# A change to a kernel

A Trainium2 kernel in Tile. Each change is traced through the code before it is run; then its result is given, and at the end why.

## The inputs

From the reference program:

~~~python
kernel_name = 'mk_prb_d2_jaxref_r4_485b62'
~~~

The reference program's inputs, by name, type and shape:

~~~text
L0_attn_hidden_states: float32 [4, 512, 512]
L0_attn_Wq: float32 [512, 2048]
L0_attn_bq: float32 [2048]
L0_attn_Wcmp: float32 [512, 1]
L0_attn_bcmp: float32 [1]
L0_attn_Wk: float32 [512, 128]
L0_attn_bk: float32 [128]
L0_attn_Wv: float32 [512, 128]
L0_attn_bv: float32 [128]
L0_attn_Wlk: float32 [512, 2048]
L0_attn_blk: float32 [2048]
L0_attn_Wlv: float32 [512, 2048]
L0_attn_blv: float32 [2048]
L0_attn_qn_w: float32 [128]
L0_attn_kn_w: float32 [128]
L0_attn_Wo: float32 [2048, 512]
L0_attn_bo: float32 [512]
L0_ffn_Wr: float32 [512, 8]
L0_ffn_We: float32 [8, 512, 512]
L0_ffn_be: float32 [8, 512]
L1_attn_wq_w: float32 [512, 512]
L1_attn_wq_b: float32 [512]
L1_attn_wk_w: float32 [512, 512]
L1_attn_wk_b: float32 [512]
L1_attn_wv_w: float32 [512, 512]
L1_attn_wv_b: float32 [512]
L1_attn_wo_w: float32 [512, 512]
L1_attn_wo_b: float32 [512]
L1_ffn_router_w: float32 [512, 8]
L1_ffn_router_b: float32 [8]
L1_ffn_expert_w: float32 [8, 512, 512]
L1_ffn_expert_b: float32 [8, 512]
L1_ffn_proj_w: float32 [512, 512]
L1_ffn_proj_b: float32 [512]
L1_ffn_norm_w: float32 [512]
~~~

## The kernel

This version passes the check below.

~~~python
import math
from contextlib import ExitStack
import numpy as np
import concourse.bass as bass
import concourse.tile as tile
from concourse import mybir
from concourse.bass import ds, ts
from concourse.masks import make_identity
from concourse._compat import with_exitstack
F32 = mybir.dt.float32
AF = mybir.ActivationFunctionType
ALU = mybir.AluOpType
AX = mybir.AxisListType
PSUM = bass.MemoryType.PSUM
P = 128
B, S, HID = 4, 512, 512
T = B * S
NT = T // P
TC = S // P
KC = HID // P
NH, D = 16, 128
RATIO = 4
C = S // RATIO
E = 8
NH1, D1 = 16, 32
HG = 2
NEG = -1e30
SCALE0 = 1.0 / math.sqrt(D)
SCALE1 = 1.0 / math.sqrt(D1)
@with_exitstack
def two_layers(ctx: ExitStack, tc: tile.TileContext, a: dict, out: bass.AP):
    nc = tc.nc
    V, G, A, PE = nc.vector, nc.gpsimd, nc.scalar, nc.tensor
    const = ctx.enter_context(tc.tile_pool(name="const", bufs=1))
    keep = ctx.enter_context(tc.tile_pool(name="keep", bufs=1))
    small = ctx.enter_context(tc.tile_pool(name="small", bufs=3))
    ps = ctx.enter_context(tc.tile_pool(name="ps", bufs=2, space=PSUM))
    layer0 = ctx.enter_context(ExitStack())
    const0 = layer0.enter_context(tc.tile_pool(name="const0", bufs=1))
    def psum(tag, name):
        return ps.tile([P, 512], F32, tag=tag, name=name, bufs={"mm": 2, "sc": 3, "tr": 2, "cx": 1}[tag])
    def load_const(name, shape, src):
        t = const0.tile(shape, F32, tag=name, name=name)
        nc.scalar.dma_start(out=t, in_=src)
        return t
    acc = keep.tile([P, NT, HID], F32, tag="acc", name="acc")
    xnT = keep.tile([P, KC, T], F32, tag="xnT", name="xnT")
    x_v = a["x"].rearrange("(n p) h -> p n h", p=P)
    for n in range(NT):
        nc.sync.dma_start(out=acc[:, n, :], in_=x_v[:, n, :])
    ident = const.tile([P, P], F32, tag="ident", name="ident")
    make_identity(nc, ident)
    nhalf = const.tile([P, 8], F32, tag="nhalf", name="nhalf")
    G.memset(nhalf, -0.5)
    ones_row = const.tile([1, P], F32, tag="ones_row", name="ones_row")
    G.memset(ones_row, 1.0)
    wr = load_const("wr", [P, KC, E], a["Wr"])
    wcmp = load_const("wcmp", [P, KC], a["Wcmp"])
    bcmp = load_const("bcmp", [1, 1], a["bcmp"])
    wk = load_const("wk", [P, KC, D], a["Wk"].rearrange("(k p) d -> p k d", p=P))
    wv = load_const("wv", [P, KC, D], a["Wv"].rearrange("(k p) d -> p k d", p=P))
    bkv = const0.tile([P, 2, D], F32, tag="bkv", name="bkv")
    nc.scalar.dma_start(out=bkv[:, 0, :], in_=a["bk"].partition_broadcast(P))
    nc.scalar.dma_start(out=bkv[:, 1, :], in_=a["bv"].partition_broadcast(P))
    eidx = const.tile([P, E], F32, tag="eidx", name="eidx")
    nc.scalar.dma_start(out=eidx, in_=a["c_eidx"])
    cmask = load_const("cmask", [P, TC, C], a["c_cmask"])
    lmask = load_const("lmask", [P, 2, P], a["c_lmask"])
    cos = load_const("cos", [P, TC + 1, D], a["c_cos"])
    sin = load_const("sin", [P, TC + 1, D // 2], a["c_sin"])
    nw = const0.tile([P, 2, D], F32, tag="nw", name="nw")
    nc.scalar.dma_start(out=nw[:, 0, :], in_=a["qn_w"].partition_broadcast(P))
    nc.scalar.dma_start(out=nw[:, 1, :], in_=a["kn_w"].partition_broadcast(P))
    beo = const0.tile([E + 1, HID], F32, tag="beo", name="beo")
    nc.scalar.dma_start(out=beo[0:E, :], in_=a["be"])
    nc.scalar.dma_start(out=beo[E : E + 1, :], in_=a["bo"].unsqueeze(0))
    t1 = const0.tile([P, TC + 1, 2, D], F32, tag="t1", name="t1")
    t2 = const0.tile([P, TC + 1, 2, D // 2], F32, tag="t2", name="t2")
    for w in range(2):
        G.tensor_tensor(
            t1[:, :, w, :], cos, nw[:, w, :].unsqueeze(1).to_broadcast([P, TC + 1, D]), ALU.mult
        )
        for half, other in ((0, 1), (1, 0)):
            G.tensor_tensor(
                t2[:, :, w, ts(half, 32)],
                sin[:, :, ts(half, 32)],
                nw[:, w, ts(other, 32)].unsqueeze(1).to_broadcast([P, TC + 1, 32]),
                ALU.mult,
            )
    def rsqrt(out_, in_, mul, add, n):
        G.tensor_scalar(out_, in_, mul, add, ALU.mult, ALU.add)
        G.tensor_tensor(out_, out_, nhalf[:, 0:n], ALU.pow)
    def layernorm(n, pool, stats):
        st = small.tile([P, 6], F32, tag="st", name=f"st_{n}")
        V.bn_stats(st, acc[:, n, :])
        V.bn_aggr(stats[:, n, :], st)
        rsqrt(stats[:, n, 1:2], stats[:, n, 1:2], 1.0, 1e-5, 1)
        xn = pool.tile([P, HID], F32, tag="xn", name=f"xn_{n}")
        V.tensor_scalar(xn, acc[:, n, :], stats[:, n, 0:1], stats[:, n, 1:2], ALU.subtract, ALU.mult)
        tr = psum("tr", f"trx_{n}")
        for k in range(KC):
            PE.transpose(tr[:, ts(k, P)], xn[:, ts(k, P)], ident)
        A.copy(xnT[:, :, ts(n, P)], tr.rearrange("p (k t) -> p k t", k=KC))
    def route(w_sb, bias, gates, pool, name):
        lp = psum("mm", f"lp_{name}")
        for n in range(NT):
            for k in range(KC):
                PE.matmul(
                    lp[:, ts(n, E)], lhsT=xnT[:, k, ts(n, P)], rhs=w_sb[:, k, :],
                    start=(k == 0), stop=(k == KC - 1),
                )
        lp3 = lp[:, 0 : NT * E].rearrange("p (n e) -> p n e", e=E)
        full = [P, NT, E]
        lg = pool.tile(full, F32, tag="lg", name=f"lg_{name}")
        if bias is None:
            V.tensor_copy(lg, lp3)
        else:
            V.tensor_tensor(lg, lp3, bias.unsqueeze(1).to_broadcast(full), ALU.add)
        m, oh = [], []
        for i in range(2):
            mi = pool.tile([P, NT], F32, tag=f"m{i}", name=f"m{i}_{name}")
            V.tensor_reduce(mi, lg, AX.X, ALU.max)
            key = pool.tile(full, F32, tag="key", name=f"key{i}_{name}")
            V.tensor_tensor(key, lg, mi.unsqueeze(2).to_broadcast(full), ALU.is_equal)
            V.tensor_tensor(key, key, eidx.unsqueeze(1).to_broadcast(full), ALU.mult)
            km = pool.tile([P, NT], F32, tag="km", name=f"km{i}_{name}")
            V.tensor_reduce(km, key, AX.X, ALU.max)
            o = pool.tile(full, F32, tag=f"oh{i}", name=f"oh{i}_{name}")
            V.tensor_tensor(o, key, km.unsqueeze(2).to_broadcast(full), ALU.is_equal)
            if i == 0:
                V.scalar_tensor_tensor(
                    lg.rearrange("p n e -> p (n e)"), o.rearrange("p n e -> p (n e)"), -3e38,
                    lg.rearrange("p n e -> p (n e)"), ALU.mult, ALU.add,
                )
            m.append(mi)
            oh.append(o)
        e2 = pool.tile([P, NT], F32, tag="e2", name=f"e2_{name}")
        V.tensor_tensor(e2, m[1], m[0], ALU.subtract)
        A.activation(e2, e2, AF.Exp)
        g1 = pool.tile([P, NT], F32, tag="g1", name=f"g1_{name}")
        V.tensor_scalar(g1, e2, 1.0, None, ALU.add)
        V.reciprocal(g1, g1)
        V.tensor_tensor(e2, e2, g1, ALU.mult)
        V.tensor_tensor(oh[0], oh[0], g1.unsqueeze(2).to_broadcast(full), ALU.mult)
        V.tensor_tensor(oh[1], oh[1], e2.unsqueeze(2).to_broadcast(full), ALU.mult)
        V.tensor_tensor(gates, oh[0], oh[1], ALU.add)
    stats0 = const0.tile([P, NT, 2], F32, tag="stats", name="stats0")
    ckT = const0.tile([P, B, C], F32, tag="ckT", name="ckT")
    cv = const0.tile([P, B, D], F32, tag="cv", name="cv")
    wpool = layer0.enter_context(tc.tile_pool(name="wattn", bufs=2))
    def load_group(g):
        cols = slice(g * HG * D, (g + 1) * HG * D)
        ws, bs = [], []
        bqk = wpool.tile([P, 2, HG * D], F32, tag="bqk", name=f"bqk_{g}")
        bvg = wpool.tile([P, HG * D], F32, tag="bvg", name=f"bvg_{g}")
        for i, nm in enumerate(("Wq", "Wlk", "Wlv")):
            w = wpool.tile([P, KC, HG * D], F32, tag=nm, name=f"{nm}_{g}")
            nc.sync.dma_start(out=w, in_=a[nm][:, cols].rearrange("(k p) c -> p k c", p=P))
            ws.append(w)
            bsrc = a[("bq", "blk", "blv")[i]][cols].partition_broadcast(P)
            nc.sync.dma_start(out=bqk[:, i, :] if i < 2 else bvg, in_=bsrc)
        wo = wpool.tile([P, HG, HID], F32, tag="Wo", name=f"Wo_{g}")
        nc.sync.dma_start(out=wo, in_=a["Wo"][cols, :].rearrange("(h p) c -> p h c", p=P))
        return ws, bqk, bvg, wo
    groups = {0: load_group(0)}
    def rope(qb, tt1, tt2, n, inner, pool, name):
        sq = pool.tile([P, n, D], F32, tag="sq", name=f"sq_{name}")
        A.activation(sq, qb, AF.Square)
        ss = small.tile([P, n], F32, tag="ss", name=f"ss_{name}")
        V.tensor_reduce(ss, sq, AX.X, ALU.add)
        rsqrt(ss, ss, 1.0 / D, 1e-6, n)
        r1 = pool.tile([P, n, D], F32, tag="r1", name=f"r1_{name}")
        r2 = pool.tile([P, n, D // 2], F32, tag="r2", name=f"r2_{name}")
        G.tensor_tensor(inner(r1), inner(qb), tt1, ALU.mult)
        V.tensor_tensor(inner(r2[:, :, 0:32]), inner(qb[:, :, 32:64]), tt2[0], ALU.mult)
        V.tensor_tensor(inner(r2[:, :, 32:64]), inner(qb[:, :, 0:32]), tt2[1], ALU.mult)
        V.tensor_tensor(r1[:, :, 0:64], r1[:, :, 0:64], r2, ALU.add)
        G.tensor_tensor(r1, r1, ss.unsqueeze(2).to_broadcast([P, n, D]), ALU.mult)
        return r1
    def compress(b, pool):
        wps = psum("sc", f"wps_{b}")
        for k in range(KC):
            PE.matmul(wps[0:1, :], lhsT=wcmp[:, k : k + 1], rhs=xnT[:, k, ts(b, S)],
                      start=(k == 0), stop=(k == KC - 1))
        w1 = pool.tile([1, C, RATIO], F32, tag="w1", name=f"w1_{b}")
        V.tensor_scalar(w1, wps[0:1, :].rearrange("p (c r) -> p c r", r=RATIO), bcmp[:, 0:1], None, ALU.add)
        mx = pool.tile([1, C], F32, tag="wmx", name=f"wmx_{b}")
        V.tensor_reduce(mx, w1, AX.X, ALU.max)
        full = [1, C, RATIO]
        V.tensor_tensor(w1, w1, mx.unsqueeze(2).to_broadcast(full), ALU.subtract)
        A.activation(w1, w1, AF.Exp)
        V.tensor_reduce(mx, w1, AX.X, ALU.add)
        V.reciprocal(mx, mx)
        V.tensor_tensor(w1, w1, mx.unsqueeze(2).to_broadcast(full), ALU.mult)
        wB = psum("sc", f"wB_{b}")
        PE.matmul(wB, lhsT=ones_row, rhs=w1.rearrange("p c r -> p (c r)"), start=True, stop=True)
        entT = pool.tile([P, KC, C], F32, tag="entT", name=f"entT_{b}")
        for k in range(KC):
            prod = pool.tile([P, C, RATIO], F32, tag="prod", name=f"prod_{b}_{k}")
            V.tensor_tensor(prod.rearrange("p c r -> p (c r)"), xnT[:, k, ts(b, S)], wB, ALU.mult)
            V.tensor_reduce(entT[:, k, :], prod, AX.X, ALU.add)
        kv = psum("sc", f"kv_{b}")
        for i, w in enumerate((wk, wv)):
            for k in range(KC):
                PE.matmul(kv[:, ts(i, D)], lhsT=entT[:, k, :], rhs=w[:, k, :],
                          start=(k == 0), stop=(k == KC - 1))
        V.tensor_tensor(cv[:, b, :], kv[:, ts(1, D)], bkv[:, 1, :], ALU.add)
        ck = pool.tile([P, 1, D], F32, tag="ck", name=f"ck_{b}")
        V.tensor_tensor(ck[:, 0, :], kv[:, ts(0, D)], bkv[:, 0, :], ALU.add)
        r = rope(ck, t1[:, TC, 1:2, :], (t2[:, TC, 1:2, 0:32], t2[:, TC, 1:2, 32:64]), 1,
                 lambda t: t, pool, f"ck_{b}")
        tr = psum("tr", f"trck_{b}")
        PE.transpose(tr[:, 0:C], r[:, 0, :], ident)
        A.copy(ckT[:, b, :], tr[:, 0:C])
    with tc.tile_pool(name="ffn0", bufs=2) as fp:
        def load_expert(e):
            w = fp.tile([P, KC, HID], F32, tag="we", name=f"we_{e}", bufs=3)
            nc.sync.dma_start(out=w, in_=a["We"][e].rearrange("(k p) f -> p k f", p=P))
            return w
        we = {0: load_expert(0), 1: load_expert(1)}
        for n in range(NT):
            layernorm(n, fp, stats0)
        gates = fp.tile([P, NT, E + 1], F32, tag="gates", name="gates0", bufs=1)
        V.memset(gates[:, :, E : E + 1], 1.0)
        route(wr, None, gates[:, :, 0:E], fp, "r0")
        for n in range(NT):
            gt = psum("sc", f"gt_{n}")
            PE.matmul(gt[0 : E + 1, 0:P], lhsT=gates[:, n, :], rhs=ident, start=True, stop=True)
            gT = fp.tile([E + 1, P], F32, tag="gT", name=f"gT_{n}")
            A.copy(gT, gt[0 : E + 1, 0:P])
            bp = psum("mm", f"bp_{n}")
            PE.matmul(bp, lhsT=gT, rhs=beo, start=True, stop=True)
            V.tensor_tensor(acc[:, n, :], acc[:, n, :], bp, ALU.add)
        for e in range(E):
            if e + 2 < E:
                we[e + 2] = load_expert(e + 2)
            w = we.pop(e)
            for n in range(NT):
                hp = psum("mm" if n % 2 else "sc", f"hp_{e}_{n}")
                for k in range(KC):
                    PE.matmul(hp, lhsT=xnT[:, k, ts(n, P)], rhs=w[:, k, :],
                              start=(k == 0), stop=(k == KC - 1))
                V.scalar_tensor_tensor(acc[:, n, :], hp, gates[:, n, e : e + 1], acc[:, n, :],
                                       ALU.mult, ALU.add)
            if e < B:
                compress(e, fp)
    with tc.tile_pool(name="qkv", bufs=2) as qp, tc.tile_pool(name="att0", bufs=2) as wk0:
        def project(g, b):
            (w_q, w_k, w_v), bqk, bvg, _ = groups[g]
            qkT = qp.tile([P, 2 * HG, S], F32, tag="qkT", name=f"qkT_{g}_{b}")
            lv = qp.tile([P, TC, HG * D], F32, tag="lv", name=f"lv_{g}_{b}")
            todo = []
            def piece(t):
                nm = f"{g}_{b}_{t}"
                cols = ds(b * S + t * P, P)
                pq = psum("mm", f"pq_{nm}")
                for i, w in enumerate((w_q, w_k)):
                    for k in range(KC):
                        PE.matmul(pq[:, ts(i, HG * D)], lhsT=xnT[:, k, cols], rhs=w[:, k, :],
                                  start=(k == 0), stop=(k == KC - 1))
                qb = wk0.tile([P, 2 * HG, D], F32, tag="qb", name=f"qb_{nm}")
                V.tensor_tensor(qb.rearrange("p h d -> p (h d)"), pq,
                                bqk.rearrange("p w c -> p (w c)"), ALU.add)
                pv = psum("mm", f"pv_{nm}")
                for k in range(KC):
                    PE.matmul(pv[:, 0 : HG * D], lhsT=xnT[:, k, cols], rhs=w_v[:, k, :],
                              start=(k == 0), stop=(k == KC - 1))
                V.tensor_tensor(lv[:, t, :], pv[:, 0 : HG * D], bvg, ALU.add)
                r = rope(
                    qb, t1[:, t].unsqueeze(2).to_broadcast([P, 2, HG, D]),
                    [t2[:, t, :, ts(i, 32)].unsqueeze(2).to_broadcast([P, 2, HG, 32]) for i in range(2)],
                    2 * HG, lambda x: x.rearrange("p (w h) d -> p w h d", w=2), wk0, nm,
                )
                def back():
                    tr = psum("tr", f"trq_{nm}")
                    for h in range(2 * HG):
                        PE.transpose(tr[:, ts(h, P)], r[:, h, :], ident)
                    A.copy(qkT[:, :, ts(t, P)], tr.rearrange("p (h t) -> p h t", h=2 * HG))
                return back
            return qkT, lv, piece
        def scores(g, b, h, qkT):
            nm = f"{g}_{b}_{h}"
            sp = psum("sc", f"sp_{nm}")
            for t in range(TC):
                PE.matmul(sp[:, ts(t, C)], lhsT=qkT[:, h, ts(t, P)], rhs=ckT[:, b, :],
                          start=True, stop=True)
            s = wk0.tile([P, TC, C], F32, tag="s", name=f"s_{nm}")
            V.tensor_tensor(s, sp.rearrange("p (t c) -> p t c", c=C), cmask, ALU.add)
            lps = [psum("sc", f"lp{i}_{nm}") for i in range(2)]
            for t in range(TC):
                lo = P if t == 0 else 0
                first = max(t - 1, 0)
                PE.matmul(lps[t // 2][:, ds((t % 2) * 256 + lo, 256 - lo)], lhsT=qkT[:, h, ts(t, P)],
                          rhs=qkT[:, HG + h, first * P : (t + 1) * P], start=True, stop=True)
            lm = small.tile([P, 2, TC], F32, tag="lm", name=f"lm_{nm}")
            l = wk0.tile([P, TC, 2 * P], F32, tag="l", name=f"l_{nm}")
            for t in range(TC):
                lo = P if t == 0 else 0
                V.tensor_tensor_reduce(
                    l[:, t, lo:], lps[t // 2][:, ds((t % 2) * 256 + lo, 256 - lo)],
                    lmask.rearrange("p w j -> p (w j)")[:, lo:], 1.0, -3e38, ALU.add, ALU.max,
                    lm[:, 1, t : t + 1],
                )
            top = small.tile([P, TC, 8], F32, tag="top", name=f"top_{nm}")
            rep = wk0.tile([P, TC, C], F32, tag="rep", name=f"rep_{nm}")
            for t in range(TC):
                V.max(top[:, t, :], s[:, t, :])
                V.match_replace(rep[:, t, :], top[:, t, :], s[:, t, :], NEG)
            V.tensor_copy(lm[:, 0, :], top[:, :, 0])
            V.tensor_scalar(lm, lm, -SCALE0, 1e20, ALU.mult, ALU.min)
            V.tensor_tensor(rep, s, rep, ALU.not_equal)
            sums = small.tile([P, 2, TC], F32, tag="sums", name=f"sums_{nm}")
            for t in range(TC):
                A.activation(s[:, t, :], s[:, t, :], AF.Exp, bias=lm[:, 0, t : t + 1], scale=SCALE0)
            for t in range(TC):
                lo = P if t == 0 else 0
                A.activation(l[:, t, lo:], l[:, t, lo:], AF.Exp, bias=lm[:, 1, t : t + 1],
                             scale=SCALE0, accum_out=sums[:, 1, t : t + 1])
            G.tensor_tensor(s, s, rep, ALU.mult)
            V.tensor_reduce(sums[:, 0, :], s, AX.X, ALU.add)
            V.tensor_scalar(sums, sums, 1e-9, None, ALU.max)
            V.reciprocal(sums, sums)
            V.tensor_scalar(sums, sums, 0.5, None, ALU.mult)
            G.tensor_tensor(s, s, sums[:, 0, :].unsqueeze(2).to_broadcast([P, TC, C]), ALU.mult)
            for t in range(TC):
                lo = P if t == 0 else 0
                V.tensor_scalar(l[:, t, lo:], l[:, t, lo:], sums[:, 1, t : t + 1], None, ALU.mult)
            return s, l
        def turn(g, b, h, s, l):
            nm = f"{g}_{b}_{h}"
            tr = psum("tr", f"trs_{nm}")
            for t in range(TC):
                PE.transpose(tr[:, ts(t, P)], s[:, t, :], ident)
            sT = wk0.tile([P, S], F32, tag="sT", name=f"sT_{nm}")
            A.copy(sT, tr)
            lT = wk0.tile([P, TC, 2 * P], F32, tag="lT", name=f"lT_{nm}")
            for half in range(2):
                tr = psum("tr", f"trl{half}_{nm}")
                n = 512 if half == 0 else 384
                for t in (2 * half, 2 * half + 1):
                    at = (t % 2) * 256
                    PE.transpose(tr[:, ds(at, P)], l[:, t, P:], ident)
                    if t + 1 < TC:
                        PE.transpose(tr[:, ds(at + P, P)], l[:, t + 1, 0:P], ident)
                dst = lT.rearrange("p t q -> p (t q)")[:, ds(half * 512, n)]
                (A.copy if half else V.tensor_copy)(dst, tr[:, 0:n])
            return sT, lT
        def context(g, b, h, sT, lT, lv, cT):
            cx = psum("cx", f"cx_{g}_{b}_{h}")
            PE.matmul(cx, lhsT=cv[:, b, :], rhs=sT, start=True, stop=False)
            for t in range(TC):
                n = 256 if t + 1 < TC else 128
                PE.matmul(cx[:, ds(t * P, n)], lhsT=lv[:, t, ts(h, D)], rhs=lT[:, t, 0:n],
                          start=False, stop=(t == TC - 1))
            A.copy(cT[:, h, :], cx)
        def output(g, b, cT):
            wo = groups[g][3]
            for t in range(TC):
                op = psum("mm", f"op_{g}_{b}_{t}")
                for h in range(HG):
                    PE.matmul(op, lhsT=cT[:, h, ts(t, P)], rhs=wo[:, h, :],
                              start=(h == 0), stop=(h == HG - 1))
                n = b * TC + t
                V.tensor_tensor(acc[:, n, :], acc[:, n, :], op, ALU.add)
        steps = [(g, b) for g in range(NH // HG) for b in range(B)]
        qkT, lv, piece = project(*steps[0])
        for t in range(TC):
            piece(t)()
        for i, (g, b) in enumerate(steps):
            if b == 0 and g + 1 < NH // HG:
                groups[g + 1] = load_group(g + 1)
            nxt = project(*steps[i + 1]) if i + 1 < len(steps) else None
            cT = qp.tile([P, HG, S], F32, tag="cT", name=f"cT_{g}_{b}")
            w0 = scores(g, b, 0, qkT)
            backs = [nxt[2](0)] if nxt else []
            w1_ = scores(g, b, 1, qkT)
            if nxt:
                backs.append(nxt[2](1))
            t0 = turn(g, b, 0, *w0)
            for f in backs:
                f()
            backs = [nxt[2](2)] if nxt else []
            context(g, b, 0, *t0, lv, cT)
            t1_ = turn(g, b, 1, *w1_)
            if nxt:
                backs.append(nxt[2](3))
            context(g, b, 1, *t1_, lv, cT)
            for f in backs:
                f()
            output(g, b, cT)
            if nxt:
                qkT, lv, piece = nxt
    layer0.close()
    w1p = ctx.enter_context(tc.tile_pool(name="w1", bufs=1))
    rw = w1p.tile([P, KC, E], F32, tag="rw", name="rw")
    nc.scalar.dma_start(out=rw, in_=a["rw"])
    rb = w1p.tile([P, E], F32, tag="rb", name="rb")
    nc.scalar.dma_start(out=rb, in_=a["rb"].partition_broadcast(P))
    eb = w1p.tile([P, E, KC], F32, tag="eb", name="eb")
    nc.scalar.dma_start(out=eb, in_=a["eb"])
    rows = {}
    for nm in ("pb", "nw1", "wo_b", "wv_b"):
        rows[nm] = w1p.tile([P, HID], F32, tag=nm, name=nm)
        nc.scalar.dma_start(out=rows[nm], in_=a[nm].partition_broadcast(P))
    qkb = w1p.tile([P, 2, KC], F32, tag="qkb", name="qkb")
    nc.scalar.dma_start(out=qkb, in_=a["qkb"])
    stats1 = w1p.tile([P, NT, 2], F32, tag="stats1", name="stats1")
    wa = {}
    with tc.tile_pool(name="ffn1", bufs=2) as fp:
        def load_expert1(e):
            w = fp.tile([P, KC, HID], F32, tag="ew", name=f"ew_{e}")
            nc.sync.dma_start(out=w, in_=a["ew"][e].rearrange("(k p) f -> p k f", p=P))
            return w
        ew = {0: load_expert1(0)}
        for n in range(NT):
            layernorm(n, fp, stats1)
        gates = fp.tile([P, NT, E], F32, tag="gates1", name="gates1", bufs=1)
        route(rw, rb, gates, fp, "r1")
        comb = fp.tile([P, KC, T], F32, tag="comb", name="comb", bufs=1)
        for e in range(E):
            if e + 1 < E:
                ew[e + 1] = load_expert1(e + 1)
            if e == 1:
                pw = fp.tile([P, KC, HID], F32, tag="pw", name="pw", bufs=1)
                nc.sync.dma_start(out=pw, in_=a["pw"].rearrange("(k p) f -> p k f", p=P))
            if e == 2:
                for nm in ("wqT", "wkT", "wvT", "woT"):
                    wa[nm] = w1p.tile([P, KC, HID], F32, tag=nm, name=nm)
                    nc.sync.dma_start(out=wa[nm], in_=a[nm].rearrange("(k p) f -> p k f", p=P))
            w = ew.pop(e)
            for b in range(B):
                gp = psum("sc", f"gp_{e}_{b}")
                for t in range(TC):
                    n = b * TC + t
                    PE.matmul(gp[:, ts(t, P)], lhsT=gates[:, n, e : e + 1].to_broadcast([P, P]),
                              rhs=ident, start=True, stop=True)
                gB = fp.tile([P, S], F32, tag="gB", name=f"gB_{e}_{b}")
                A.copy(gB, gp)
                for f in range(KC):
                    hp = psum("mm" if f % 2 else "sc", f"h1_{e}_{b}_{f}")
                    for k in range(KC):
                        PE.matmul(hp, lhsT=w[:, k, ts(f, P)], rhs=xnT[:, k, ts(b, S)],
                                  start=(k == 0), stop=(k == KC - 1))
                    sl = fp.tile([P, S], F32, tag="sl", name=f"sl_{e}_{b}_{f}", bufs=3)
                    A.activation(sl, hp, AF.Silu, bias=eb[:, e, f : f + 1])
                    dst = comb[:, f, ts(b, S)]
                    if e == 0:
                        V.tensor_tensor(dst, sl, gB, ALU.mult)
                    else:
                        V.tensor_tensor(sl, sl, gB, ALU.mult)
                        G.tensor_tensor(dst, dst, sl, ALU.add)
        for n in range(NT):
            y = fp.tile([P, HID], F32, tag="y", name=f"y_{n}")
            V.tensor_scalar(y, acc[:, n, :], stats1[:, n, 0:1], stats1[:, n, 1:2], ALU.subtract, ALU.mult)
            op = psum("mm", f"po_{n}")
            for f in range(KC):
                PE.matmul(op, lhsT=comb[:, f, ts(n, P)], rhs=pw[:, f, :],
                          start=(f == 0), stop=(f == KC - 1))
            G.tensor_tensor(y, y, rows["pb"], ALU.add)
            V.tensor_tensor(y, y, op, ALU.add)
            sq = fp.tile([P, HID], F32, tag="ysq", name=f"ysq_{n}")
            ss = small.tile([P, 1], F32, tag="yss", name=f"yss_{n}")
            A.activation(sq, y, AF.Square, accum_out=ss)
            rsqrt(ss, ss, 1.0 / HID, 1e-6, 1)
            V.scalar_tensor_tensor(y, y, ss[:, 0:1], rows["nw1"], ALU.mult, ALU.mult)
            G.tensor_tensor(y, y, rows["wo_b"], ALU.add)
            V.tensor_tensor(acc[:, n, :], acc[:, n, :], y, ALU.add)
    with tc.tile_pool(name="att1", bufs=2) as ap_:
        out_v = out.rearrange("(n p) h -> n p h", p=P)
        NJ = NH1 * D1 // P
        HJ = P // D1
        def values(b):
            v = ap_.tile([P, TC, HID], F32, tag="v", name=f"v1_{b}")
            for t in range(TC):
                vp = psum("mm", f"vp_{b}_{t}")
                for k in range(KC):
                    PE.matmul(vp, lhsT=xnT[:, k, ds(b * S + t * P, P)], rhs=wa["wvT"][:, k, :],
                              start=(k == 0), stop=(k == KC - 1))
                V.tensor_tensor(v[:, t, :], vp, rows["wv_b"], ALU.add)
            return v
        def queries(b, j):
            qk = ap_.tile([P, 2, S], F32, tag="qk", name=f"qk_{b}_{j}")
            for i, nm in enumerate(("wqT", "wkT")):
                qp_ = psum("mm", f"qp_{b}_{j}_{i}")
                for k in range(KC):
                    PE.matmul(qp_, lhsT=wa[nm][:, k, ts(j, P)], rhs=xnT[:, k, ts(b, S)],
                              start=(k == 0), stop=(k == KC - 1))
                A.activation(qk[:, i, :], qp_, AF.Identity, bias=qkb[:, i, j : j + 1])
            return qk
        def weights(b, j, h, qk):
            nm = f"{b}_{j}_{h}"
            rows_ = ds(h * D1, D1)
            mx = small.tile([P, TC], F32, tag="mx1", name=f"mx1_{nm}")
            sm = small.tile([P, TC], F32, tag="sm1", name=f"sm1_{nm}")
            pr = ap_.tile([P, TC, S], F32, tag="pr", name=f"pr_{nm}")
            for t in range(TC):
                sp = psum("sc", f"s1_{nm}_{t}")
                PE.matmul(sp, lhsT=qk[rows_, 0, ts(t, P)], rhs=qk[rows_, 1, :], start=True, stop=True)
                V.tensor_reduce(mx[:, t : t + 1], sp, AX.X, ALU.max, negate=True)
                V.tensor_scalar(mx[:, t : t + 1], mx[:, t : t + 1], SCALE1, None, ALU.mult)
                A.activation(pr[:, t, :], sp, AF.Exp, bias=mx[:, t : t + 1], scale=SCALE1,
                             accum_out=sm[:, t : t + 1])
            V.reciprocal(sm, sm)
            for t in range(TC):
                V.tensor_scalar(pr[:, t, :], pr[:, t, :], sm[:, t : t + 1], None, ALU.mult)
            return pr
        def attend(b, j, h, pr, v, cx):
            nm = f"{b}_{j}_{h}"
            for kc in range(TC):
                tr = psum("tr", f"trp_{nm}_{kc}")
                for t in range(TC):
                    PE.transpose(tr[:, ts(t, P)], pr[:, t, ts(kc, P)], ident)
                pT = ap_.tile([P, S], F32, tag="pT", name=f"pT_{nm}_{kc}", bufs=4)
                (A.copy if kc % 2 else V.tensor_copy)(pT, tr)
                PE.matmul(cx[ds(h * D1, D1), :], lhsT=v[:, kc, ds(j * P + h * D1, D1)], rhs=pT,
                          start=(kc == 0), stop=(kc == TC - 1))
        units = [(b, j, h) for b in range(B) for j in range(NJ) for h in range(HJ)]
        v, qk, cT, cx, pend = None, None, None, None, None
        def finish(b, j, h, pr, v_):
            nonlocal cT, cx
            if h == 0:
                cx = psum("cx", f"cx1_{b}_{j}")
                if j == 0:
                    cT = ap_.tile([P, NJ, S], F32, tag="cT1", name=f"cT1_{b}")
            attend(b, j, h, pr, v_, cx)
            if h == HJ - 1:
                A.copy(cT[:, j, :], cx)
                if j == NJ - 1:
                    for t in range(TC):
                        n = b * TC + t
                        op = psum("mm", f"o1_{n}")
                        for jj in range(NJ):
                            PE.matmul(op, lhsT=cT[:, jj, ts(t, P)], rhs=wa["woT"][:, jj, :],
                                      start=(jj == 0), stop=(jj == NJ - 1))
                        V.tensor_tensor(acc[:, n, :], acc[:, n, :], op, ALU.add)
                        nc.sync.dma_start(out=out_v[n], in_=acc[:, n, :])
        for b, j, h in units:
            if h == 0:
                if j == 0:
                    v = values(b)
                qk = queries(b, j)
            pr = weights(b, j, h, qk)
            if pend is not None:
                finish(*pend)
            pend = (b, j, h, pr, v)
        finish(*pend)
def _constants():
    half = 32
    f = np.float32
    inv = (f(1.0) / np.power(f(10000.0), np.arange(half, dtype=f) * f(2.0 / 64))).astype(f)
    pos = np.arange(S, dtype=f)
    ang = pos[:, None] * inv[None, :]
    c, s = np.cos(ang).astype(f), np.sin(ang).astype(f)
    cos = np.concatenate([c, c, np.ones((S, D - 64), f)], axis=1)
    sin = np.concatenate([-s, s], axis=1)
    ends = np.arange(1, C + 1) * RATIO - 1
    def lay(t):
        return np.ascontiguousarray(
            np.concatenate([t.reshape(TC, P, -1), t[ends][None]], axis=0).transpose(1, 0, 2)
        )
    i = np.arange(P)
    tok = np.arange(S).reshape(TC, P)
    cmask = np.where(ends[None, None, :] <= tok.T[:, :, None], f(0), f(NEG)).astype(f)
    j = np.arange(2 * P)
    rel = i[:, None] + P - j[None, :]
    lmask = np.where((rel >= 0) & (rel <= P), f(0), f(NEG)).astype(f).reshape(P, 2, P)
    return {
        "c_cos": lay(cos),
        "c_sin": lay(sin),
        "c_cmask": np.ascontiguousarray(cmask),
        "c_lmask": lmask,
        "c_eidx": np.ascontiguousarray(np.broadcast_to(np.arange(E, 0, -1, dtype=f), (P, E))),
    }
def kernel(**inputs):
    import concourse.bacc as _bacc
    from concourse.bass_utils import run_bass_kernel_spmd as _run
    x = {k: np.asarray(v) for k, v in inputs.items()}
    def chunked(w):
        return w.reshape(KC, P, -1).transpose(1, 0, 2)
    arrays = {
        "x": x["L0_attn_hidden_states"].reshape(T, HID),
        "Wq": x["L0_attn_Wq"], "bq": x["L0_attn_bq"],
        "Wcmp": chunked(x["L0_attn_Wcmp"])[:, :, 0], "bcmp": x["L0_attn_bcmp"].reshape(1, 1),
        "Wk": x["L0_attn_Wk"], "bk": x["L0_attn_bk"],
        "Wv": x["L0_attn_Wv"], "bv": x["L0_attn_bv"],
        "Wlk": x["L0_attn_Wlk"], "blk": x["L0_attn_blk"],
        "Wlv": x["L0_attn_Wlv"], "blv": x["L0_attn_blv"],
        "qn_w": x["L0_attn_qn_w"], "kn_w": x["L0_attn_kn_w"],
        "Wo": x["L0_attn_Wo"], "bo": x["L0_attn_bo"],
        "Wr": chunked(x["L0_ffn_Wr"]), "We": x["L0_ffn_We"], "be": x["L0_ffn_be"],
        "wqT": x["L1_attn_wq_w"].T, "wkT": x["L1_attn_wk_w"].T,
        "wvT": x["L1_attn_wv_w"].T, "woT": x["L1_attn_wo_w"].T,
        "qkb": np.stack([chunked(x["L1_attn_wq_b"])[:, :, 0], chunked(x["L1_attn_wk_b"])[:, :, 0]], axis=1),
        "wv_b": x["L1_attn_wv_b"], "wo_b": x["L1_attn_wo_b"],
        "rw": chunked(x["L1_ffn_router_w"]), "rb": x["L1_ffn_router_b"],
        "ew": x["L1_ffn_expert_w"],
        "eb": x["L1_ffn_expert_b"].reshape(E, KC, P).transpose(2, 0, 1),
        "pw": x["L1_ffn_proj_w"], "pb": x["L1_ffn_proj_b"], "nw1": x["L1_ffn_norm_w"],
    }
    arrays.update(_constants())
    nc = _bacc.Bacc("TRN2", target_bir_lowering=False, num_devices=1)
    feeds, aps = {}, {}
    for name, v in arrays.items():
        v = np.ascontiguousarray(v)
        feeds[f"in_{name}"] = v
        aps[name] = nc.dram_tensor(f"in_{name}", v.shape, mybir.dt.from_np(v.dtype), kind="ExternalInput").ap()
    out = nc.dram_tensor("out", (T, HID), F32, kind="ExternalOutput").ap()
    with tile.TileContext(nc) as tc:
        two_layers(tc, aps, out)
    r = _run(nc, [feeds], core_ids=[0])
    return r.results[0]["out"].reshape(B, S, HID)
~~~

## The check

Each version is built for the chip and then run in the instruction-level simulator with its race detector on. The run must end, and the outputs must be finite and agree with the reference within bounds. A version can fail by a data race, a semaphore race, a deadlock, NaN or inf, wrong values, a read of memory that it has not written, or a refusal by the build. The simulator fills memory that was never written with NaN and refuses most reads of bytes that still belong to an earlier tile. Tile gives a tile its slot at its first write; tiles of one tag take their slots in the order in which the code first writes them, while other ready work may be reordered; a deadlock over slots is found when the kernel is built.

## Change 1, to the kernel above

~~~diff
--- before.py
+++ after.py
@@ -8,10 +8,12 @@
 from concourse.masks import make_identity
 from concourse._compat import with_exitstack
 F32 = mybir.dt.float32
+I32 = mybir.dt.int32
 AF = mybir.ActivationFunctionType
 ALU = mybir.AluOpType
 AX = mybir.AxisListType
 PSUM = bass.MemoryType.PSUM
+DRAM = bass.MemoryType.DRAM
 P = 128
 B, S, HID = 4, 512, 512
 T = B * S
@@ -22,6 +24,7 @@
 RATIO = 4
 C = S // RATIO
 E = 8
+NS = 2 * T // P + E - 1
 NH1, D1 = 16, 32
 HG = 2
 NEG = -1e30
@@ -71,9 +74,24 @@
     nw = const0.tile([P, 2, D], F32, tag="nw", name="nw")
     nc.scalar.dma_start(out=nw[:, 0, :], in_=a["qn_w"].partition_broadcast(P))
     nc.scalar.dma_start(out=nw[:, 1, :], in_=a["kn_w"].partition_broadcast(P))
-    beo = const0.tile([E + 1, HID], F32, tag="beo", name="beo")
-    nc.scalar.dma_start(out=beo[0:E, :], in_=a["be"])
-    nc.scalar.dma_start(out=beo[E : E + 1, :], in_=a["bo"].unsqueeze(0))
+    bo = const0.tile([P, HID], F32, tag="bo", name="bo")
+    nc.scalar.dma_start(out=bo, in_=a["bo"].partition_broadcast(P))
+    ones_sq = const.tile([P, P], F32, tag="ones_sq", name="ones_sq")
+    G.memset(ones_sq, 1.0)
+    def load_kept(name, shape, src):
+        t = const.tile(shape, F32, tag=name, name=name)
+        nc.scalar.dma_start(out=t, in_=src)
+        return t
+    tri = load_kept("tri", [P, P], a["c_tri"])
+    tri8 = load_kept("tri8", [P, E, E], a["c_tri8"])
+    tile0 = load_kept("tile0", [P, NS], a["c_tile0"])
+    part = load_kept("part", [P, 1], a["c_part"])
+    dram = ctx.enter_context(tc.tile_pool(name="dram", bufs=1, space=DRAM))
+    xs = dram.tile([NS * P, HID], F32, tag="xs", name="xs")
+    zero = const.tile([P, P], F32, tag="zero", name="zero")
+    G.memset(zero, 0.0)
+    nc.sync.dma_start(out=xs.rearrange("(p i) (k c) -> p (i k) c", p=P, c=P),
+                      in_=zero.unsqueeze(1).to_broadcast([P, NS * KC, P]))
     t1 = const0.tile([P, TC + 1, 2, D], F32, tag="t1", name="t1")
     t2 = const0.tile([P, TC + 1, 2, D // 2], F32, tag="t2", name="t2")
     for w in range(2):
@@ -95,13 +113,13 @@
         V.bn_stats(st, acc[:, n, :])
         V.bn_aggr(stats[:, n, :], st)
         rsqrt(stats[:, n, 1:2], stats[:, n, 1:2], 1.0, 1e-5, 1)
-        xn = pool.tile([P, HID], F32, tag="xn", name=f"xn_{n}")
+        xn = pool.tile([P, HID], F32, tag="xn", name=f"xn_{n}", bufs=3)
         V.tensor_scalar(xn, acc[:, n, :], stats[:, n, 0:1], stats[:, n, 1:2], ALU.subtract, ALU.mult)
         tr = psum("tr", f"trx_{n}")
         for k in range(KC):
             PE.transpose(tr[:, ts(k, P)], xn[:, ts(k, P)], ident)
         A.copy(xnT[:, :, ts(n, P)], tr.rearrange("p (k t) -> p k t", k=KC))
-    def route(w_sb, bias, gates, pool, name):
+    def route(w_sb, bias, pool, name):
         lp = psum("mm", f"lp_{name}")
         for n in range(NT):
             for k in range(KC):
@@ -134,16 +152,99 @@
                 )
             m.append(mi)
             oh.append(o)
-        e2 = pool.tile([P, NT], F32, tag="e2", name=f"e2_{name}")
-        V.tensor_tensor(e2, m[1], m[0], ALU.subtract)
-        A.activation(e2, e2, AF.Exp)
-        g1 = pool.tile([P, NT], F32, tag="g1", name=f"g1_{name}")
-        V.tensor_scalar(g1, e2, 1.0, None, ALU.add)
-        V.reciprocal(g1, g1)
-        V.tensor_tensor(e2, e2, g1, ALU.mult)
-        V.tensor_tensor(oh[0], oh[0], g1.unsqueeze(2).to_broadcast(full), ALU.mult)
-        V.tensor_tensor(oh[1], oh[1], e2.unsqueeze(2).to_broadcast(full), ALU.mult)
-        V.tensor_tensor(gates, oh[0], oh[1], ALU.add)
+        gate = pool.tile([P, 2, NT], F32, tag="gate", name=f"gate_{name}", bufs=1)
+        V.tensor_tensor(gate[:, 1, :], m[1], m[0], ALU.subtract)
+        A.activation(gate[:, 1, :], gate[:, 1, :], AF.Exp)
+        V.tensor_scalar(gate[:, 0, :], gate[:, 1, :], 1.0, None, ALU.add)
+        V.reciprocal(gate[:, 0, :], gate[:, 0, :])
+        V.tensor_tensor(gate[:, 1, :], gate[:, 1, :], gate[:, 0, :], ALU.mult)
+        return oh, gate
+    def plan(oh, pool, name):
+        full = [P, NT, E]
+        flat = lambda t: t.rearrange("p n e -> p (n e)")
+        sel = pool.tile(full, F32, tag="sel", name=f"sel_{name}", bufs=1)
+        V.tensor_tensor(sel, oh[0], oh[1], ALU.add)
+        run, s = sel, 1
+        while s < NT:
+            nxt = pool.tile(full, F32, tag="run", name=f"run{s}_{name}")
+            V.tensor_copy(nxt[:, 0:s, :], run[:, 0:s, :])
+            V.tensor_tensor(nxt[:, s:, :], run[:, s:, :], run[:, 0 : NT - s, :], ALU.add)
+            run, s = nxt, 2 * s
+        before = pool.tile(full, F32, tag="before", name=f"before_{name}", bufs=1)
+        V.tensor_tensor(before, run, sel, ALU.subtract)
+        rk = psum("mm", f"rk_{name}")
+        PE.matmul(rk[:, 0 : NT * E], lhsT=tri, rhs=flat(sel), start=True, stop=False)
+        PE.matmul(rk[:, 0 : NT * E], lhsT=ones_sq, rhs=flat(before), start=False, stop=True)
+        PE.matmul(rk[:, ds(NT * E, E)], lhsT=ones_sq, rhs=run[:, NT - 1, :], start=True, stop=True)
+        cnt = pool.tile([P, E], F32, tag="cnt", name=f"cnt_{name}", bufs=1)
+        V.tensor_copy(cnt, rk[:, ds(NT * E, E)])
+        wide = [P, E, NT]
+        big = pool.tile(wide, F32, tag="big", name=f"big_{name}", bufs=1)
+        V.tensor_tensor(big, cnt.unsqueeze(2).to_broadcast(wide),
+                        tile0[:, 0:NT].unsqueeze(1).to_broadcast(wide), ALU.is_gt)
+        nt = pool.tile([P, E], F32, tag="nt", name=f"nt_{name}", bufs=1)
+        V.tensor_reduce(nt, big, AX.X, ALU.add)
+        V.tensor_scalar(nt, nt, float(P), None, ALU.mult)
+        upto = pool.tile([P, E, E], F32, tag="upto", name=f"upto_{name}", bufs=1)
+        V.tensor_tensor(upto, nt.unsqueeze(1).to_broadcast([P, E, E]), tri8, ALU.mult)
+        end = pool.tile([P, E], F32, tag="end", name=f"end_{name}", bufs=1)
+        V.tensor_reduce(end, upto, AX.X, ALU.add)
+        V.tensor_tensor(nt, end, nt, ALU.subtract)
+        pos = pool.tile(full, F32, tag="pos", name=f"pos_{name}", bufs=1)
+        V.tensor_tensor(pos, rk[:, 0 : NT * E].rearrange("p (n e) -> p n e", e=E),
+                        nt.unsqueeze(1).to_broadcast(full), ALU.add)
+        slot = pool.tile([P, 2, NT], I32, tag="slot", name=f"slot_{name}", bufs=1)
+        for k in range(2):
+            own = pool.tile(full, F32, tag="own", name=f"own{k}_{name}")
+            V.tensor_tensor(own, oh[k], pos, ALU.mult)
+            at = pool.tile([P, NT], F32, tag="at", name=f"at{k}_{name}")
+            V.tensor_reduce(at, own, AX.X, ALU.add)
+            V.tensor_copy(slot[:, k, :], at)
+        past = pool.tile([P, NS, E], F32, tag="past", name=f"past_{name}", bufs=1)
+        V.tensor_tensor(past, tile0.unsqueeze(2).to_broadcast([P, NS, E]),
+                        end.unsqueeze(1).to_broadcast([P, NS, E]), ALU.is_ge)
+        te = pool.tile([P, NS], F32, tag="te", name=f"te_{name}", bufs=1)
+        V.tensor_reduce(te, past, AX.X, ALU.add)
+        V.tensor_scalar(te, te, float(E - 1), float(P), ALU.min, ALU.mult)
+        V.tensor_scalar(te, te, part[:, 0:1], None, ALU.add)
+        wrow = pool.tile([P, NS], I32, tag="wrow", name=f"wrow_{name}", bufs=1)
+        V.tensor_copy(wrow, te)
+        return slot, wrow
+    def at_rows(idx):
+        return bass.IndirectOffsetOnAxis(ap=idx, axis=0)
+    def dispatch(stats, slot, pool, name):
+        for n in range(NT):
+            xn = pool.tile([P, HID], F32, tag="xn", name=f"xd_{name}_{n}", bufs=3)
+            V.tensor_scalar(xn, acc[:, n, :], stats[:, n, 0:1], stats[:, n, 1:2], ALU.subtract, ALU.mult)
+            for k in range(2):
+                G.indirect_dma_start(out=xs, out_offset=at_rows(slot[:, k, n : n + 1]),
+                                     in_=xn, in_offset=None)
+    def expert_tile(i, ys, wrow, w_all, func, pool, name):
+        nm = f"{name}_{i}"
+        w = pool.tile([P, (KC + 1) * HID], F32, tag="we", name=f"we_{nm}")
+        G.indirect_dma_start(out=w, out_offset=None, in_=w_all, in_offset=at_rows(wrow[:, i : i + 1]))
+        xr = pool.tile([P, HID], F32, tag="xr", name=f"xr_{nm}")
+        nc.sync.dma_start(out=xr, in_=xs[ts(i, P), :])
+        tr = psum("tr", f"trm_{nm}")
+        for k in range(KC):
+            PE.transpose(tr[:, ts(k, P)], xr[:, ts(k, P)], ident)
+        xT = pool.tile([P, KC, P], F32, tag="xT", name=f"xT_{nm}")
+        A.copy(xT, tr.rearrange("p (k t) -> p k t", k=KC))
+        hp = psum("sc", f"hp_{nm}")
+        for k in range(KC):
+            PE.matmul(hp, lhsT=xT[:, k, :], rhs=w[:, ts(k, HID)], start=(k == 0), stop=(k == KC - 1))
+        y = pool.tile([P, HID], F32, tag="yr", name=f"yr_{nm}")
+        V.tensor_tensor(y, hp, w[:, ts(KC, HID)], ALU.add)
+        if func is not None:
+            A.activation(y, y, func)
+        nc.sync.dma_start(out=ys[ts(i, P), :], in_=y)
+    def gather(ys, slot, n, pool, name):
+        rs = []
+        for k in range(2):
+            r = pool.tile([P, HID], F32, tag=f"row{k}", name=f"row{k}_{name}_{n}")
+            G.indirect_dma_start(out=r, out_offset=None, in_=ys, in_offset=at_rows(slot[:, k, n : n + 1]))
+            rs.append(r)
+        return rs
     stats0 = const0.tile([P, NT, 2], F32, tag="stats", name="stats0")
     ckT = const0.tile([P, B, C], F32, tag="ckT", name="ckT")
     cv = const0.tile([P, B, D], F32, tag="cv", name="cv")
@@ -213,37 +314,22 @@
         PE.transpose(tr[:, 0:C], r[:, 0, :], ident)
         A.copy(ckT[:, b, :], tr[:, 0:C])
     with tc.tile_pool(name="ffn0", bufs=2) as fp:
-        def load_expert(e):
-            w = fp.tile([P, KC, HID], F32, tag="we", name=f"we_{e}", bufs=3)
-            nc.sync.dma_start(out=w, in_=a["We"][e].rearrange("(k p) f -> p k f", p=P))
-            return w
-        we = {0: load_expert(0), 1: load_expert(1)}
         for n in range(NT):
             layernorm(n, fp, stats0)
-        gates = fp.tile([P, NT, E + 1], F32, tag="gates", name="gates0", bufs=1)
-        V.memset(gates[:, :, E : E + 1], 1.0)
-        route(wr, None, gates[:, :, 0:E], fp, "r0")
+        oh, gate = route(wr, None, fp, "r0")
+        slot, wrow = plan(oh, fp, "p0")
+        dispatch(stats0, slot, fp, "l0")
+        ys = dram.tile([NS * P, HID], F32, tag="ys_l0", name="ys_l0")
         for n in range(NT):
-            gt = psum("sc", f"gt_{n}")
-            PE.matmul(gt[0 : E + 1, 0:P], lhsT=gates[:, n, :], rhs=ident, start=True, stop=True)
-            gT = fp.tile([E + 1, P], F32, tag="gT", name=f"gT_{n}")
-            A.copy(gT, gt[0 : E + 1, 0:P])
-            bp = psum("mm", f"bp_{n}")
-            PE.matmul(bp, lhsT=gT, rhs=beo, start=True, stop=True)
-            V.tensor_tensor(acc[:, n, :], acc[:, n, :], bp, ALU.add)
-        for e in range(E):
-            if e + 2 < E:
-                we[e + 2] = load_expert(e + 2)
-            w = we.pop(e)
-            for n in range(NT):
-                hp = psum("mm" if n % 2 else "sc", f"hp_{e}_{n}")
-                for k in range(KC):
-                    PE.matmul(hp, lhsT=xnT[:, k, ts(n, P)], rhs=w[:, k, :],
-                              start=(k == 0), stop=(k == KC - 1))
-                V.scalar_tensor_tensor(acc[:, n, :], hp, gates[:, n, e : e + 1], acc[:, n, :],
+            G.tensor_tensor(acc[:, n, :], acc[:, n, :], bo, ALU.add)
+        for b in range(B):
+            compress(b, fp)
+        for i in range(NS):
+            expert_tile(i, ys, wrow, a["We"], None, fp, "l0")
+        for n in range(NT):
+            for k, r in enumerate(gather(ys, slot, n, fp, "l0")):
+                V.scalar_tensor_tensor(acc[:, n, :], r, gate[:, k, n : n + 1], acc[:, n, :],
                                        ALU.mult, ALU.add)
-            if e < B:
-                compress(e, fp)
     with tc.tile_pool(name="qkv", bufs=2) as qp, tc.tile_pool(name="att0", bufs=2) as wk0:
         def project(g, b):
             (w_q, w_k, w_v), bqk, bvg, _ = groups[g]
@@ -396,8 +482,6 @@
     nc.scalar.dma_start(out=rw, in_=a["rw"])
     rb = w1p.tile([P, E], F32, tag="rb", name="rb")
     nc.scalar.dma_start(out=rb, in_=a["rb"].partition_broadcast(P))
-    eb = w1p.tile([P, E, KC], F32, tag="eb", name="eb")
-    nc.scalar.dma_start(out=eb, in_=a["eb"])
     rows = {}
     for nm in ("pb", "nw1", "wo_b", "wv_b"):
         rows[nm] = w1p.tile([P, HID], F32, tag=nm, name=nm)
@@ -407,55 +491,34 @@
     stats1 = w1p.tile([P, NT, 2], F32, tag="stats1", name="stats1")
     wa = {}
     with tc.tile_pool(name="ffn1", bufs=2) as fp:
-        def load_expert1(e):
-            w = fp.tile([P, KC, HID], F32, tag="ew", name=f"ew_{e}")
-            nc.sync.dma_start(out=w, in_=a["ew"][e].rearrange("(k p) f -> p k f", p=P))
-            return w
-        ew = {0: load_expert1(0)}
         for n in range(NT):
             layernorm(n, fp, stats1)
-        gates = fp.tile([P, NT, E], F32, tag="gates1", name="gates1", bufs=1)
-        route(rw, rb, gates, fp, "r1")
-        comb = fp.tile([P, KC, T], F32, tag="comb", name="comb", bufs=1)
-        for e in range(E):
-            if e + 1 < E:
-                ew[e + 1] = load_expert1(e + 1)
-            if e == 1:
-                pw = fp.tile([P, KC, HID], F32, tag="pw", name="pw", bufs=1)
-                nc.sync.dma_start(out=pw, in_=a["pw"].rearrange("(k p) f -> p k f", p=P))
-            if e == 2:
+        pw = fp.tile([P, KC, HID], F32, tag="pw", name="pw", bufs=1)
+        nc.sync.dma_start(out=pw, in_=a["pw"].rearrange("(k p) f -> p k f", p=P))
+        oh, gate = route(rw, rb, fp, "r1")
+        slot, wrow = plan(oh, fp, "p1")
+        dispatch(stats1, slot, fp, "l1")
+        ys = dram.tile([NS * P, HID], F32, tag="ys_l1", name="ys_l1")
+        for i in range(NS):
+            if i == NS // 2:
                 for nm in ("wqT", "wkT", "wvT", "woT"):
                     wa[nm] = w1p.tile([P, KC, HID], F32, tag=nm, name=nm)
                     nc.sync.dma_start(out=wa[nm], in_=a[nm].rearrange("(k p) f -> p k f", p=P))
-            w = ew.pop(e)
-            for b in range(B):
-                gp = psum("sc", f"gp_{e}_{b}")
-                for t in range(TC):
-                    n = b * TC + t
-                    PE.matmul(gp[:, ts(t, P)], lhsT=gates[:, n, e : e + 1].to_broadcast([P, P]),
-                              rhs=ident, start=True, stop=True)
-                gB = fp.tile([P, S], F32, tag="gB", name=f"gB_{e}_{b}")
-                A.copy(gB, gp)
-                for f in range(KC):
-                    hp = psum("mm" if f % 2 else "sc", f"h1_{e}_{b}_{f}")
-                    for k in range(KC):
-                        PE.matmul(hp, lhsT=w[:, k, ts(f, P)], rhs=xnT[:, k, ts(b, S)],
-                                  start=(k == 0), stop=(k == KC - 1))
-                    sl = fp.tile([P, S], F32, tag="sl", name=f"sl_{e}_{b}_{f}", bufs=3)
-                    A.activation(sl, hp, AF.Silu, bias=eb[:, e, f : f + 1])
-                    dst = comb[:, f, ts(b, S)]
-                    if e == 0:
-                        V.tensor_tensor(dst, sl, gB, ALU.mult)
-                    else:
-                        V.tensor_tensor(sl, sl, gB, ALU.mult)
-                        G.tensor_tensor(dst, dst, sl, ALU.add)
+            expert_tile(i, ys, wrow, a["ew"], AF.Silu, fp, "l1")
         for n in range(NT):
+            r0, r1 = gather(ys, slot, n, fp, "l1")
+            V.tensor_scalar(r0, r0, gate[:, 0, n : n + 1], None, ALU.mult)
+            V.scalar_tensor_tensor(r0, r1, gate[:, 1, n : n + 1], r0, ALU.mult, ALU.add)
+            tr = psum("tr", f"trc_{n}")
+            for f in range(KC):
+                PE.transpose(tr[:, ts(f, P)], r0[:, ts(f, P)], ident)
+            cT_ = fp.tile([P, KC, P], F32, tag="combT", name=f"combT_{n}")
+            A.copy(cT_, tr.rearrange("p (k t) -> p k t", k=KC))
+            op = psum("mm", f"po_{n}")
+            for f in range(KC):
+                PE.matmul(op, lhsT=cT_[:, f, :], rhs=pw[:, f, :], start=(f == 0), stop=(f == KC - 1))
             y = fp.tile([P, HID], F32, tag="y", name=f"y_{n}")
             V.tensor_scalar(y, acc[:, n, :], stats1[:, n, 0:1], stats1[:, n, 1:2], ALU.subtract, ALU.mult)
-            op = psum("mm", f"po_{n}")
-            for f in range(KC):
-                PE.matmul(op, lhsT=comb[:, f, ts(n, P)], rhs=pw[:, f, :],
-                          start=(f == 0), stop=(f == KC - 1))
             G.tensor_tensor(y, y, rows["pb"], ALU.add)
             V.tensor_tensor(y, y, op, ALU.add)
             sq = fp.tile([P, HID], F32, tag="ysq", name=f"ysq_{n}")
@@ -569,6 +632,10 @@
         "c_sin": lay(sin),
         "c_cmask": np.ascontiguousarray(cmask),
         "c_lmask": lmask,
+        "c_tri": np.triu(np.ones((P, P), f), 1),
+        "c_tri8": np.ascontiguousarray(np.broadcast_to(np.tril(np.ones((E, E), f)), (P, E, E))),
+        "c_tile0": np.ascontiguousarray(np.broadcast_to(np.arange(NS, dtype=f) * P, (P, NS))),
+        "c_part": np.arange(P, dtype=f)[:, None],
         "c_eidx": np.ascontiguousarray(np.broadcast_to(np.arange(E, 0, -1, dtype=f), (P, E))),
     }
 def kernel(**inputs):
@@ -577,6 +644,10 @@
     x = {k: np.asarray(v) for k, v in inputs.items()}
     def chunked(w):
         return w.reshape(KC, P, -1).transpose(1, 0, 2)
+    def by_partition(w, bias):
+        w = w.reshape(E, KC, P, HID).transpose(0, 2, 1, 3).reshape(E, P, KC * HID)
+        bias = np.broadcast_to(bias[:, None, :], (E, P, HID))
+        return np.concatenate([w, bias], axis=2).reshape(E * P, (KC + 1) * HID)
     arrays = {
         "x": x["L0_attn_hidden_states"].reshape(T, HID),
         "Wq": x["L0_attn_Wq"], "bq": x["L0_attn_bq"],
@@ -587,14 +658,13 @@
         "Wlv": x["L0_attn_Wlv"], "blv": x["L0_attn_blv"],
         "qn_w": x["L0_attn_qn_w"], "kn_w": x["L0_attn_kn_w"],
         "Wo": x["L0_attn_Wo"], "bo": x["L0_attn_bo"],
-        "Wr": chunked(x["L0_ffn_Wr"]), "We": x["L0_ffn_We"], "be": x["L0_ffn_be"],
+        "Wr": chunked(x["L0_ffn_Wr"]), "We": by_partition(x["L0_ffn_We"], x["L0_ffn_be"]),
         "wqT": x["L1_attn_wq_w"].T, "wkT": x["L1_attn_wk_w"].T,
         "wvT": x["L1_attn_wv_w"].T, "woT": x["L1_attn_wo_w"].T,
         "qkb": np.stack([chunked(x["L1_attn_wq_b"])[:, :, 0], chunked(x["L1_attn_wk_b"])[:, :, 0]], axis=1),
         "wv_b": x["L1_attn_wv_b"], "wo_b": x["L1_attn_wo_b"],
         "rw": chunked(x["L1_ffn_router_w"]), "rb": x["L1_ffn_router_b"],
-        "ew": x["L1_ffn_expert_w"],
-        "eb": x["L1_ffn_expert_b"].reshape(E, KC, P).transpose(2, 0, 1),
+        "ew": by_partition(x["L1_ffn_expert_w"], x["L1_ffn_expert_b"]),
         "pw": x["L1_ffn_proj_w"], "pb": x["L1_ffn_proj_b"], "nw1": x["L1_ffn_norm_w"],
     }
     arrays.update(_constants())
~~~

### Trace

1. The diff in order.
- `NS = 2*2048/128 + 7 = 39`, plus I32 and DRAM aliases.
- Constants: `beo` becomes `bo` [P,512]. New `const` tiles are `ones_sq`, `tri`, `tri8`, `tile0`, `part` and `zero`. A DRAM pool holds `xs` [4992,512], which is zero-filled.
- `xn` gets bufs=3. `route` returns one-hots and `gate`.
- New helpers: `plan` (PSUM "mm"), `dispatch` (scatter), `expert_tile` (PSUM "tr" and "sc") and `gather`.
- The layer 0 and layer 1 FFN bodies are replaced; `eb` goes away.
- Host: the `c_tri`, `c_tri8`, `c_tile0` and `c_part` arrays, and `by_partition` weights [1024,2560].

2. Zero fill. `xs.rearrange("(p i) (k c) -> p (i k) c", p=P, c=P)` has i=39 and k=4. The i step is 512 and the k step is 128, so (i k) merges to 156 steps of 128. The source is `zero.unsqueeze(1).to_broadcast([P, NS * KC, P])`, the same shape, and `zero` is memset first. There are 128×156 = 19968 runs over 16 engines, 1248 each; the Trainium skill's DMA page puts the ceiling at 65,535. A repeated source is allowed there, and the destination names each element once. Every row of `xs` is therefore finite before any read.

3. Are the one-hots still 0/1 when `plan` reads them? The lines scaling `oh[0]` and `oh[1]` are removed. `o` is `is_equal(key, km)` with `key` = equality × 8..1, so exactly one expert per token is 1. The -3e38 addition excludes the first choice from the second, so the two choices differ. `oh0` and `oh1` have separate tags.

4. Scan: s = 1, 2, 4, 8.
- Trip s=1 copies column 0 and adds `run[:,1:]` and `run[:,0:15]`. The s=4 trip reuses the slot of s=1, whose reader was the s=2 trip. The last trip gives the inclusive sum over 16 token tiles. `before = run - sel` is exclusive.
- `tri = triu(.,1)` has tri[k,m]=1 for m>k, and matmul computes lhsT.T @ rhs. So row m receives the count of partitions k<m in the same token tile. The `ones_sq` product adds all earlier tiles. The sum is the exclusive rank.

5. Does the third matmul's `start=True` in the same bank lose the first group? Columns 0..127 are complete (`stop=True`) before columns 128..135 start. The Trainium skill's PSUM page says only bits are cleared, not data. No later accumulation touches columns 0..127, so the rank survives.

6. Slots. `is_gt` of `cnt` against 0,128,...,1920 gives ceil(cnt/128): 0 gives 0, 128 gives 1, 129 gives 2, 2048 gives 16. Multiplied by 128 this is `nt`. `tri8` is lower triangular, so `end[e]` sums e' ≤ e, and `end - nt` is the start. With counts 130, 100, ... the first ends are 256 and 384, and expert 1 starts at 256. Slots within one scatter are distinct, which the DMA page's unique-index rule requires; across a layer's scatters they are distinct too. The upper bound is floor((4096 + 8×127)/128) = 39 tiles, so the largest slot is below 4992. Values are small integers, so the fp32 to I32 copy is exact.

7. Expert per tile. `te` counts experts with end ≤ 128i. In the example i=0 and i=1 give 0 and i=2 gives 1. Past the last used tile it is 8, clamped to 7. The row index is te×128 + partition, at most 1023, inside the 1024 rows. An empty expert has end equal to its predecessor's and is skipped correctly.

8. Host layout. `by_partition` puts row e·128+p, column k·512+f equal to W[e, k·128+p, f]. The kernel uses `w[:, ts(k, HID)]` against `xT[:, k, :]`, whose partitions are hidden index k·128+p. Bias occupies columns 2048..2559, read as `w[:, ts(KC, HID)]`. Shapes agree at [P,2560].

9. Arithmetic. Layer 0 formerly added gate-weighted `be` plus `bo`; now y = h + be is gated, and `bo` is added once by G from SBUF. Does `bo` corrupt dispatch? `dispatch` reads `acc` earlier in code order, and the later G write to the same tile carries a WAR dependence. Layer 1 formerly summed gate·silu(h+eb); `expert_tile` applies Silu after the bias, then `r0` combines both gates and is transposed for `pw`. Equivalent.

10. DRAM ordering. The writers of `xs` are the fill on sync and 32 scatters from G; `xr` on sync reads it. All name the same pool tile, scatters naming it whole, so Tile's RAW/WAR/WAW tracking orders them by completion semaphores. The layer 1 scatters follow the layer 0 `xr` reads by WAR. Padding rows in layer 1 hold layer 0 data, but their outputs are never gathered. `ys` is fully written by 39 tiles before the whole-tensor gather. The index tiles are written before use.

11. Slots and queues. `xn` has three buffers and `we` two, each with one consuming chain and no cycle. PSUM tags stay within tr 2, sc 3 and mm 2. G touches only SBUF and DRAM. Scalar pointers `part[:,0:1]` and `gate[:,k,n:n+1]` are [P,1] fp32.

12. Space, in bytes per partition.
- Attention phase: keep 65536, const 1088+1952 = 3040, const0 27156 (`bo` equals `beo` at 2048), wattn 38912, small 804, qkv 32768, att0 43008. Total 211224, against about 208 KiB: about 1,600 free.
- FFN0: base 135448 plus xn 6144, route and gate 4608, plan 6264, we 20480, xr/xT/yr 12288, rows 8192 and compress 16896. Total 210320: about 2,500 free.
- Rounding each tile to 32 bytes costs a few hundred bytes and fits. Rounding each small tile to 128 bytes would add about 2900 in attention and overflow; the printed lines do not fix the granularity.

13. Pool order. `layer0.close()` frees `const0` and `wattn` while the later-opened `dram` stays open. It lies in another memory space, so the SBUF order of release is unaffected.

14. Weighing. No arithmetic, ordering or bounds fault was found. The riskiest access is the indirect scatter into `xs` followed by `xr`; it closes on `out=xs` naming the whole tracked tile. The remaining doubt is the thin SBUF margin in attention. The forecast is a pass.

Verdict before the run: it passes the check (chance of passing: 73 in 100).

### Result

The version passed the check. It also gave the right result on a Trainium2 chip.

## Why change 1 passed

A near version produced NaN or inf:

~~~text
NonfiniteError: xs_l0_520 has 53760 nan elements, 82.03125%
~~~

From that version to this one:

~~~diff
--- before.py
+++ after.py
@@ -88,4 +88,9 @@
     part = load_kept("part", [P, 1], a["c_part"])
     dram = ctx.enter_context(tc.tile_pool(name="dram", bufs=1, space=DRAM))
+    xs = dram.tile([NS * P, HID], F32, tag="xs", name="xs")
+    zero = const.tile([P, P], F32, tag="zero", name="zero")
+    G.memset(zero, 0.0)
+    nc.sync.dma_start(out=xs.rearrange("(p i) (k c) -> p (i k) c", p=P, c=P),
+                      in_=zero.unsqueeze(1).to_broadcast([P, NS * KC, P]))
     t1 = const0.tile([P, TC + 1, 2, D], F32, tag="t1", name="t1")
     t2 = const0.tile([P, TC + 1, 2, D // 2], F32, tag="t2", name="t2")
@@ -209,5 +214,4 @@
         return bass.IndirectOffsetOnAxis(ap=idx, axis=0)
     def dispatch(stats, slot, pool, name):
-        xs = dram.tile([NS * P, HID], F32, tag=f"xs_{name}", name=f"xs_{name}")
         for n in range(NT):
             xn = pool.tile([P, HID], F32, tag="xn", name=f"xd_{name}_{n}", bufs=3)
@@ -216,6 +220,5 @@
                 G.indirect_dma_start(out=xs, out_offset=at_rows(slot[:, k, n : n + 1]),
                                      in_=xn, in_offset=None)
-        return xs
-    def expert_tile(i, xs, ys, wrow, w_all, func, pool, name):
+    def expert_tile(i, ys, wrow, w_all, func, pool, name):
         nm = f"{name}_{i}"
         w = pool.tile([P, (KC + 1) * HID], F32, tag="we", name=f"we_{nm}")
@@ -316,5 +319,5 @@
         oh, gate = route(wr, None, fp, "r0")
         slot, wrow = plan(oh, fp, "p0")
-        xs = dispatch(stats0, slot, fp, "l0")
+        dispatch(stats0, slot, fp, "l0")
         ys = dram.tile([NS * P, HID], F32, tag="ys_l0", name="ys_l0")
         for n in range(NT):
@@ -323,5 +326,5 @@
             compress(b, fp)
         for i in range(NS):
-            expert_tile(i, xs, ys, wrow, a["We"], None, fp, "l0")
+            expert_tile(i, ys, wrow, a["We"], None, fp, "l0")
         for n in range(NT):
             for k, r in enumerate(gather(ys, slot, n, fp, "l0")):
@@ -495,5 +498,5 @@
         oh, gate = route(rw, rb, fp, "r1")
         slot, wrow = plan(oh, fp, "p1")
-        xs = dispatch(stats1, slot, fp, "l1")
+        dispatch(stats1, slot, fp, "l1")
         ys = dram.tile([NS * P, HID], F32, tag="ys_l1", name="ys_l1")
         for i in range(NS):
@@ -502,5 +505,5 @@
                     wa[nm] = w1p.tile([P, KC, HID], F32, tag=nm, name=nm)
                     nc.sync.dma_start(out=wa[nm], in_=a[nm].rearrange("(k p) f -> p k f", p=P))
-            expert_tile(i, xs, ys, wrow, a["ew"], AF.Silu, fp, "l1")
+            expert_tile(i, ys, wrow, a["ew"], AF.Silu, fp, "l1")
         for n in range(NT):
             r0, r1 = gather(ys, slot, n, fp, "l1")
~~~

The easiest place to break is the padding. `plan` rounds each expert's count up to whole tiles of 128, so `xs` has 39 × 128 = 4992 rows, while the 32 scatters of a layer write only 2048 × 2 = 4096. That leaves 896 rows unscattered, yet `expert_tile` reads every tile whole with `xr`, from `xs[ts(i, P), :]`.

The fill from `zero` into `xs.rearrange("(p i) (k c) -> p (i k) c", p=P, c=P)` covers all 4992 rows. It precedes the scatters in the code and writes the same DRAM tile, so Tile orders it before them. In layer 1 the same `xs` serves again, and its padding is zero or an old layer 0 row, finite either way.

The near version made a fresh `xs_{name}` inside `dispatch` with no fill. Its message counts 53760 NaN of 128 × 512 = 65536 elements, which is 105 whole rows. So 23 rows of that tile had been scattered; likely it is the part-filled last tile of one expert. The message names `xs_l0_520` but not the reading instruction; likely that is the `xr` load.

The rule comes from the check: the simulator fills memory never written with NaN. Padding results are never gathered. The near version's behaviour on a chip is not shown.

The trace in hindsight. The forecast was right. Step 2 decided it: the fill writes every row of `xs` before any read.

Step 10 is false in one clause, "Padding rows in layer 1 hold layer 0 data". A row that neither layer's scatters reached still holds zero; 896 rows are padding in each layer. Its "32 scatters" is the count for one layer; the two layers make 64. The clause does not alter the verdict, since zeros are finite too.

Step 12's sums recount: 211224 and 210320 bytes, about 1,600 and about 2,500 under about 212,800. Its open doubt, resting on a rounding that the code does not print, is settled: the build found room. The last step names the scatter and `xr` as riskiest but closes only their order, leaving the padding to step 2.

To carry over. When a change packs rows into tiles padded per group and reads the tiles whole, compare the rows scattered with the rows read, and find the write that covers the padding in the very buffer that is read.
